# A change to a kernel

A Trainium2 kernel in raw Bass. Each change is traced through the code before it is run; then its result is given, and at the end why.

## The inputs

From the reference program:

~~~python
kernel_name = 'mk_perceiver_d2_seqx_r4_09e98b'
~~~

The reference program's inputs, by name, type and shape:

~~~text
x: float32 [8, 64, 256]
ctx_1024: float32 [8, 1024, 256]
fside_Bx16xSxS2_0: float32 [8, 16, 64, 1024]
L0_xattn_Wq: float32 [256, 256]
L0_xattn_Wk: float32 [256, 256]
L0_xattn_Wv: float32 [256, 256]
L0_xattn_Wo: float32 [256, 256]
L0_xattn_W1: float32 [1024, 256]
L0_xattn_b1: float32 [1024]
L0_xattn_W2: float32 [256, 1024]
L0_xattn_b2: float32 [256]
L0_xattn_g1: float32 [256]
L0_xattn_be1: float32 [256]
L0_xattn_g2: float32 [256]
L0_xattn_be2: float32 [256]
L0_attn_Ww: float32 [256, 256]
L0_attn_Wr: float32 [256, 256]
L0_attn_decay: float32 [4]
L0_attn_log_alpha: float32 [4]
L0_ffn_Wg: float32 [8, 256, 1024]
L0_ffn_Wu: float32 [8, 256, 1024]
L0_ffn_Wd: float32 [8, 1024, 256]
L1_xattn_Wq: float32 [256, 1024]
L1_xattn_Wkv: float32 [256, 2048]
L1_xattn_Wout: float32 [1024, 256]
L1_xattn_bout: float32 [256]
L1_attn_W_qkv: float32 [768, 256]
L1_attn_W_proj: float32 [256, 256]
L1_attn_b_proj: float32 [256]
L1_attn_ln_gamma: float32 [256]
L1_attn_ln_beta: float32 [256]
L1_attn_spatial_centers: float32 [256, 2]
L1_ffn_Wr: float32 [8, 256]
L1_ffn_br: float32 [8]
L1_ffn_W1: float32 [8, 1024, 256]
L1_ffn_b1: float32 [8, 1024]
L1_ffn_W2: float32 [8, 256, 1024]
L1_ffn_b2: float32 [8, 256]
~~~

## The kernel

This version passes the check below. Parts that the changes do not touch are left out, as marked.

~~~python
import numpy as np
import concourse.bass as bass
from concourse import mybir
from concourse.alu_op_type import AluOpType as ALU
F32 = mybir.dt.float32
F32R = mybir.dt.float32r
ACT = mybir.ActivationFunctionType
AX = mybir.AxisListType
P = 128
B, S, D = 8, 64, 256
TOK = B * S
NT = TOK // P
KC = D // P
KEYS = 1024
KT = KEYS // P
H, DK = 16, 16
FF, FC = 1024, 8
NEXP = 8
MH, MD = 4, 64
LEVELS = 6
XH, XD = 16, 64
GRP, GI = 8, 8
GM = KEYS // S
EPS = 1e-5
BIG = 1e30
def const_layout():
    p = np.arange(P)[:, None]
    c = np.arange(P)[None, :]
    c8 = np.arange(8)[None, :]
    i, j = c, p
    same = (i // S) == (j // S)
    parts = {
# ... lines 33 to 36 left out
        "half2": ((p % 32) // DK == np.arange(2)[None, :]),
        "group": np.where(p % GI == c % GI, 0.0, -BIG),
        "upper": same & (i > j),
        "dist": np.where(same & (i > j), i - j, 0),
        "low0": same & (p % 2 == 1) & (c == p - 1),
        "first": np.broadcast_to(8.0 - c8, (P, 8)),
        "rowsel": np.concatenate([np.broadcast_to(p == e, (P, P)) for e in range(NEXP)], 1),
    }
    for k in range(LEVELS):
        s = 2 ** k
        parts[f"up{k}"] = (i // (2 * s) == j // (2 * s)) & (i // s % 2 == 1) & (j // s % 2 == 0)
    at, where, cols = 0, {}, []
    for name, a in parts.items():
# ... lines 50 to 54 left out
CONST_AT, CONST = const_layout()
NVEC = 8
V_B2, V_G2, V_BE2, V_BOUT, V_BPROJ, V_LNG, V_LNB, V_RBR = range(NVEC)
TILES = [("V", n) for n in range(4)] + [("T", u, g) for u in range(6) for g in range(2)]
TILES += [("K", n) for n in range(4)] + [("T", u, g) for u in (6, 7) for g in range(2)]
def tile_bank(*tile):
    return 4 + TILES.index(tile) % 3
class Chain:
    def __init__(self, eng, sem):
        self.eng, self.sem, self.base, self.n = eng, sem, 0, 0
    def add(self, ins):
        self.n += 1
        return ins.then_inc(self.sem, 1)
    def sync(self):
        self.eng.wait_ge(self.sem, self.base + self.n)
    def step(self, ins):
        self.add(ins)
        self.sync()
    def enter(self, i, per):
        self.before, self.per = self.base + self.n, per
        self.base, self.n = i * per + self.before, 0
    def leave(self, times):
        assert self.n == self.per, self.n
        self.base, self.n = self.before + times * self.per, 0
def perceiver(nc, A, out):
    sems = {}
    def sem(name):
        if name not in sems:
            sems[name] = nc.alloc_semaphore(name)
        return sems[name]
    def sb(name, *shape):
        return nc.alloc_sbuf_tensor(name, [P, *shape], F32)
    consts = sb("consts", CONST.shape[1])
    x_tok = sb("x_tok", NT, D)
    xn_tok = sb("xn_tok", NT, D)
    y_tok = sb("y_tok", NT, D)
    tmp_tok = sb("tmp_tok", NT, D)
    xnT = sb("xnT", KC, TOK)
# ... lines 93 to 96 left out
    hT = sb("hT", FC, TOK)
    xnT_h = nc.alloc_sbuf_tensor("xnT_h", [P, KC, TOK], F32R)
    xnT_l = nc.alloc_sbuf_tensor("xnT_l", [P, KC, TOK], F32R)
    arena_base = nc.sbuf_base
    arena = sb("arena", 36000)
    PS = nc.alloc_psum_tensor("PS", [P, 8, 512], F32)
    def C(name):
        a, b = CONST_AT[name]
        return consts[:, a:b]
    class Carve:
        def __init__(self, at=0):
            self.at = at
        def __call__(self, *shape):
            n = int(np.prod(shape))
            v = arena[:, self.at:self.at + n]
            self.at += n
            assert self.at <= 36000, self.at
            if len(shape) == 1:
                return v
            names = "abcd"[:len(shape)]
            return v.rearrange(f"p ({' '.join(names)}) -> p {' '.join(names)}",
                               **{k: s for k, s in zip(names[1:], shape[1:])})
    def carve_r(carve, name, *shape):
        t = nc.alloc_sbuf_tensor_at(name, [P, *shape], F32R, offset=arena_base + 4 * carve.at)
        carve.at += int(np.prod(shape))
        assert carve.at <= 36000, carve.at
        return t
    def wide(ap):
        return ap.bitcast(F32)
    def bank(n, k=1):
        return PS[:, n:n + k, :].rearrange("p a b -> p (a b)")
    def bcast(ap, axis, shape):
        return ap.unsqueeze(axis).to_broadcast([ap.shape[0], *shape])
    def settle(eng, name):
        eng.sem_inc(sem(f"waited_{name}"), 1)
    stats = small[:, 0:24].rearrange("p (t s) -> p t s", t=NT)
    mv = small[:, 24:32].rearrange("p (t s) -> p t s", t=NT)
    var_eps, std, rstd = small[:, 32:36], small[:, 36:40], small[:, 40:44]
    zero8 = small[:, 64:64 + P]
# ... lines 136 to 142 left out
    ca.at = after_w
# ... lines 144 to 159 left out
    MT, IT, T, TT, CT, X = (cb(MH, NT, P) for _ in range(6))
# ... lines 161 to 164 left out
    CW = 6 * P
# ... lines 166 to 172 left out
    U = cd(KC, XH, TOK)
# ... lines 174 to 183 left out
    ve = ce(NT, D)
    Ze = ce(NT, H, S)
    Pz = ce(NT, H, P)
    PzT = ce(2, H, P)
    mxe, rse, rie = ce(NT, H), ce(NT, H), ce(NT, H)
    cf = Carve()
    wf1 = [cf(KC, FF) for _ in range(2)]
    wf2 = [cf(FC, D) for _ in range(2)]
    bf1 = [cf(FC) for _ in range(2)]
    wrt, b2f = cf(KC, NEXP), cf(D)
    rel = cf(2, TOK)
    logit, eq8, oh8 = cf(NT, NEXP), cf(NT, NEXP), cf(NT, NEXP)
    top = cf(NT)
    ohT = cf(TOK)
    chosen = cf(NEXP, TOK)
    def ln_dve(dve, ch, k, src, dst):
        for t in range(NT):
            ch.add(dve.bn_stats(stats[:, t, :], src[:, t, :]))
        ch.sync()
        for t in range(NT):
            ch.add(dve.bn_aggr(mv[:, t, :], stats[:, t, :]))
        ch.sync()
        dve.tensor_scalar_add(var_eps, mv[:, :, 1], EPS).then_inc(sem("ln_var"), 1)
        dve.wait_ge(sem("ln_std"), k)
        ch.step(dve.reciprocal(rstd, std))
        for t in range(NT):
            last = dve.tensor_scalar(dst[:, t, :], src[:, t, :], mv[:, t, 0:1], rstd[:, t:t + 1],
                                     ALU.subtract, ALU.mult)
            if t < NT - 1:
                ch.add(last)
        return last
    def ln_act(act, k):
        act.wait_ge(sem("ln_var"), k)
        act.activation(std, var_eps, ACT.Sqrt).then_inc(sem("ln_std"), 1)
    def tr_pe(pe, k, src, b0=0):
        pe.wait_ge(sem("tr_src"), k)
        for kc in range(KC):
            for t in range(NT):
                last = pe.transpose(PS[:, b0 + kc, t * P:(t + 1) * P],
                                    src[:, t, kc * P:(kc + 1) * P], C("ident"))
            last.then_inc(sem("tr_ps"), 1)
    def tr_dve(dve, k, dst, b0=0, affine=None):
        dve.wait_ge(sem("tr_ps"), 2 * k - 1)
        if affine:
            dve.tensor_scalar(dst[:, 0], bank(b0), cols[:, 0:1], cols[:, 2:3], ALU.mult,
                              ALU.add).then_inc(sem("tr_sb"), 1)
        else:
            dve.tensor_copy(dst[:, 0], bank(b0)).then_inc(sem("tr_sb"), 1)
    def tr_act(act, k, dst, b0=0, affine=None):
        act.wait_ge(sem("tr_ps"), 2 * k)
        if affine:
            act.activation(dst[:, 1], bank(b0 + 1), ACT.Identity, scale=cols[:, 1:2],
                           bias=cols[:, 3:4]).then_inc(sem("tr_sb"), 1)
        else:
            act.copy(dst[:, 1], bank(b0 + 1)).then_inc(sem("tr_sb"), 1)
    def split_act(act, k, b0=0):
        act.wait_ge(sem("tr_ps"), 2 * k)
        for kc in range(KC):
            act.copy(xnT_h[:, kc], bank(b0 + kc)).then_inc(sem("tr_h"), 1)
    def split_dve(dve, n, b0=0):
        for kc in range(KC):
            dve.wait_ge(sem("tr_h"), 2 * n + kc - 1)
            dve.tensor_tensor(xnT_l[:, kc], bank(b0 + kc), wide(xnT_h[:, kc]), ALU.subtract)\
               .then_inc(sem("tr_l"), 1)
    def mm3(pe, out, a, b, start=True, stop=True):
        pe.matmul(out, a[0], b[0], start=start, stop=False)
        pe.matmul(out, a[0], b[1], start=False, stop=False)
        return pe.matmul(out, a[1], b[0], start=False, stop=stop)
    def tok_mm(pe, lhsT, rhs, b0, s, n=D):
        kk = lhsT.shape[1]
        for t in range(NT):
            for k in range(kk):
                last = pe.matmul(PS[:, b0 + t // 2, (t % 2) * D:(t % 2) * D + n],
                                 lhsT[:, k, t * P:(t + 1) * P], rhs[:, k, 0:n],
                                 start=k == 0, stop=k == kk - 1)
            if t % 2:
                last.then_inc(s, 1)
    def two(ap, i):
        return ap[:, 2 * i:2 * i + 2, :].rearrange("p a b -> p (a b)")
    def vec(i):
        return bcast(vecs[:, i, :], 1, (2, D))
    def pair(ap, i):
        return ap[:, 2 * i:2 * i + 2, :]
    def bankpair(b):
        return PS[:, b, :].rearrange("p (a b) -> p a b", a=2)
    with nc.Block() as block:
        @block.sync
        def _(sp):
            sp.dma_start(x_tok[:], A["x"].rearrange("(t p) d -> p t d", p=P)).then_inc(sem("in_x"), 16)
            sp.dma_start(consts[:], A["consts"]).then_inc(sem("in_const"), 16)
            def w_in(dst, src, s):
                sp.dma_start(dst, src.rearrange("(k p) n -> p k n", p=P)).then_inc(sem(s), 16)
# ... lines 276 to 297 left out
            with sp.Fori(0, NEXP // 2) as i:
                for e2 in range(2):
                    sp.wait_ge(sem("c_wl"), i * 16 + 8 * e2 + 8)
                    settle(sp, "sp")
                    sp.dma_start(stage[e2], A["wall"][bass.ds(i * 2 + e2, 1)].rearrange("a p c n -> p (a c) n"))\
                      .then_inc(sem(f"c_w{e2}"), 16)
            sp.wait_ge(sem("x_tok"), 3)
            w_in(wq1, A["wq1"], "in_wq1")
            w_in(wkT1, A["wkT1"], "in_wk1")
            w_in(wv1, A["wv1"], "in_wvo1")
            w_in(wo1, A["wo1"], "in_wvo1")
            with sp.Fori(0, B) as b:
# ... lines 310 to 315 left out
                sp.dma_start(ctxG, A["ctxG"][bass.ds(b, 1)].rearrange("a p g n -> p (a g) n"))\
                  .then_inc(sem("d_ctxG"), 16)
            sp.wait_ge(sem("x_tok"), 4)
            w_in(wqkv, A["wqkv"], "in_wqkv")
            w_in(wproj, A["wproj"], "in_wproj")
            sp.wait_ge(sem("x_tok"), 5)
            w_in(wrt, A["wrt"], "in_wrt")
            sp.dma_start(b2f[0:NEXP], A["b2f"]).then_inc(sem("in_wrt"), 16)
            with sp.Fori(0, NEXP // 2) as i:
                for e2 in range(2):
                    sp.wait_ge(sem(f"f_wfree{e2}"), i + 1)
                    settle(sp, "sp")
                    e = bass.ds(i * 2 + e2, 1)
                    for dst, src in ((wf1, "w1f"), (wf2, "w2f")):
                        sp.dma_start(dst[e2], A[src][e].rearrange("a (k p) n -> p (a k) n", p=P))\
                          .then_inc(sem(f"f_w{e2}"), 16)
                    sp.dma_start(bf1[e2], A["b1f"][e].rearrange("a p n -> (a p) n"))\
                      .then_inc(sem(f"f_w{e2}"), 16)
            sp.wait_ge(sem("x_tok"), 6)
            sp.dma_start(out.rearrange("(t p) d -> p t d", p=P), x_tok[:]).then_inc(sem("stored"), 16)
            sp.wait_ge(sem("stored"), 16)
        @block.tensor
        def _(pe):
            pe.sem_inc(sem("a_tps"), 16)
            for e2 in range(2):
                pe.sem_inc(sem(f"f_wfree{e2}"), 1)
            pe.sem_inc(sem("d_sim"), 1)
            pe.sem_inc(sem("d_w"), 1)
            pe.sem_inc(sem("c_dn"), 4)
            pe.sem_inc(sem("f_dn"), 4)
            pe.wait_ge(sem("in_const"), 16)
            tr_pe(pe, 1, xn_tok)
            pe.wait_ge(sem("in_wq0"), 16)
            pe.wait_ge(sem("tr_sb"), 2)
            for mo in range(KC):
                for ki in range(KC):
                    last = pe.matmul(bank(2 + mo), wq0[:, ki, mo * P:(mo + 1) * P], xnT[:, ki],
                                     start=ki == 0, stop=ki == KC - 1)
                last.then_inc(sem("a_qps"), 1)
            def tile_free(b, *tile, keys=True):
                at = TILES.index(tile)
                back = 3
                while not keys and TILES[at - back][0] == "K":
                    back += 3
                old, ob = TILES[at - back], b if at >= back else b - 1
                if old[0] == "V":
                    pe.wait_ge(sem("a_vev"), ob * 4 + old[1] + 1)
                elif old[0] == "K":
                    pe.wait_ge(sem("a_kl"), (ob + 1) * 4 + old[1] + 1)
                else:
                    pe.wait_ge(sem(f"a_tev{old[2]}"), ob * 8 + old[1] + 3)
            def keys(b, free=lambda n: None):
                pe.wait_ge(sem("a_cl"), b * 2 + 3)
                for n in range(4):
                    free(n)
                    for ki in range(KC):
                        w, c = slice((n // 2) * P, (n // 2 + 1) * P), slice((n % 2) * 512, (n % 2 + 1) * 512)
                        last = mm3(pe, bank(tile_bank("K", n)), (wk_h[:, ki, w], wk_l[:, ki, w]),
                                   (ctx_h[:, ki, c], ctx_l[:, ki, c]), ki == 0, ki == KC - 1)
                    last.then_inc(sem("a_kps"), 1)
            def weighted(b, kc):
                for g in range(2):
                    pe.wait_ge(sem(f"a_tev{g}"), b * 8 + 4 * kc + 6)
                pe.wait_ge(sem("a_ot"), b * 2 + kc + 1)
                for kt in range(KT):
                    for j in range(4):
# ... lines 382 to 390 left out
                def scores(u):
                    if u % 4 == 0:
                        pe.wait_ge(sem("a_kl"), b * 4 + (2 if u < 4 else 4))
                        pe.wait_ge(sem("a_qz"), b * 4 + (2 if u < 4 else 4))
                    pe.wait_ge(sem("a_z"), b * 8 + u + 1)
                    kc, j = u // 4, u % 4
                    q = [t[:, kc, 2 * j:2 * j + 2, :].rearrange("p a b -> p (a b)") for t in (qz_h, qz_l)]
                    for half in range(2):
                        c = slice(half * 512, (half + 1) * 512)
                        last = mm3(pe, bank(2 * (u % 2) + half), q, (kT_h[:, kc, c], kT_l[:, kc, c]))
                    last.then_inc(sem("a_s"), 1)
                def transposes(u):
                    pe.wait_ge(sem("a_exp"), b * 8 + u + 1)
                    for g in range(2):
                        tile_free(b, "T", u, g, keys=not last_batch)
                        n = tile_bank("T", u, g)
                        for c in range(4):
                            last = pe.transpose(PS[:, n, c * P:(c + 1) * P],
                                                ring[:, u, (4 * g + c) * P:(4 * g + c + 1) * P], C("ident"))
                        last.then_inc(sem("a_tps"), 1)
# ... lines 411 to 435 left out
            def first_free(n):
                if n == 3:
                    pe.wait_ge(sem("a_kl"), 1)
# ... lines 439 to 517 left out
                def down(s):
                    pe.wait_ge(sem("c_hl"), i * 16 + s + 1)
                    for t in range(NT):
                        tk = slice(t * P, (t + 1) * P)
                        last = mm3(pe, PS[:, 4 + t, 0:D], (h_h[:, s % 4, tk], h_l[:, s % 4, tk]),
                                   (w_h[:, s % 4, 4 * P:], w_l[:, s % 4, 4 * P:]), False, False)
                    last.then_inc(sem("c_dn"), 1)
# ... lines 525 to 545 left out
            def q_mm(c):
                if c >= 2:
                    pe.wait_ge(sem("d_qa"), c - 1)
                    pe.wait_ge(sem("d_qd"), c - 1)
                for ki in range(KC):
                    last = pe.matmul(bank(c % 2), wq1[:, ki, c * P:(c + 1) * P], xnT[:, ki],
                                     start=ki == 0, stop=ki == KC - 1)
                last.then_inc(sem("d_q"), 1)
# ... lines 554 to 645 left out
            pe.wait_ge(sem("in_wrt"), 32)
            for t in range(NT):
                for ki in range(KC):
                    last = pe.matmul(PS[:, 2, t * NEXP:(t + 1) * NEXP], xnT[:, ki, t * P:(t + 1) * P],
                                     wrt[:, ki, :], start=ki == 0, stop=ki == KC - 1)
            last.then_inc(sem("f_log"), 1)
            pe.wait_ge(sem("f_oh"), 1)
            for t in range(NT):
                last = pe.transpose(PS[0:NEXP, 3, t * P:(t + 1) * P], oh8[:, t, :], C("ident"))
            last.then_inc(sem("f_oht"), 1)
            pe.wait_ge(sem("f_ohs"), 1)
            for e in range(NEXP):
                if e >= 2:
                    pe.wait_ge(sem("f_ch"), e - 1)
                a, _ = CONST_AT["rowsel"]
                pe.matmul(bank(e % 2), consts[0:NEXP, a + e * P:a + (e + 1) * P], ohT[0:NEXP],
                          start=True, stop=True).then_inc(sem("f_sel"), 1)
            pe.wait_ge(sem("f_ch"), NEXP)
            for t in range(NT):
                pe.matmul(PS[:, 4 + t, 0:D], ohT[0:NEXP, t * P:(t + 1) * P], b2f[0:NEXP],
                          start=True, stop=False)
            with pe.Fori(0, NEXP // 2) as i:
                def down(s):
                    pe.wait_ge(sem("f_hd"), i * 16 + s + 5)
                    for t in range(NT):
                        last = pe.matmul(PS[:, 4 + t, 0:D], hT[:, s % 4, t * P:(t + 1) * P],
                                         wf2[s // 8][:, s % 8, :], start=False, stop=False)
                    last.then_inc(sem("f_dn"), 1)
                    if s % 8 == 7:
                        pe.drain().then_inc(sem(f"f_wfree{s // 8}"), 1)
                for s in range(16):
                    e2, c = s // 8, s % 8
                    if c == 0:
                        pe.wait_ge(sem(f"f_w{e2}"), i * 48 + 48)
                    pe.wait_ge(sem("f_hd"), i * 16 + s + 1)
                    for ki in range(KC):
                        last = pe.matmul(bank(s % 4), wf1[e2][:, ki, c * P:(c + 1) * P], xnT[:, ki],
                                         start=ki == 0, stop=ki == KC - 1)
                    last.then_inc(sem("f_up"), 1)
                    if s >= 2:
                        down(s - 2)
                down(14)
                down(15)
            for t in range(NT):
                last = pe.matmul(PS[:, 4 + t, 0:D], zero8[0:NEXP], b2f[0:NEXP], start=False, stop=True)
            last.then_inc(sem("f_done"), 1)
        @block.scalar
        def _(act):
            act.sem_inc(sem("a_tev1"), 2)
            ln_act(act, 1)
            tr_act(act, 1, xnT)
# ... lines 697 to 699 left out
            for mo in range(KC):
                act.wait_ge(sem("a_qsb"), mo + 1)
                act.copy(q_h[:, mo], qT0[:, mo]).then_inc(sem("a_qh"), 1)
            act.wait_ge(sem("in_wkv0"), 32)
            act.copy(wk_h[:], wk0).then_inc(sem("a_wkvh"), 1)
            act.copy(wv_h[:], wv0).then_inc(sem("a_wkvh"), 1)
            def context(b, ki):
                act.wait_ge(sem("a_ctx_in"), b * 16 + 16)
                act.copy(ctx_h[:, ki], ctxT0[:, ki]).then_inc(sem("a_ch"), 1)
            def keys(b):
                for n in range(4):
                    act.wait_ge(sem("a_kps"), b * 4 + n + 1)
                    act.copy(kT_h[:, n // 2, (n % 2) * 512:(n % 2 + 1) * 512], bank(tile_bank("K", n)))\
                       .then_inc(sem("a_kh"), 1)
            def batch(b, last_batch=False):
                def exps(u):
                    act.wait_ge(sem("a_z"), b * 8 + u + 3)
                    act.activation(ring[:, u, :], ring[:, u, :], ACT.Exp, bias=nmax0[:, u:u + 1], scale=-1.0,
                                   accum_out=rsum0[:, u:u + 1]).then_inc(sem("a_exp"), 1)
                def evac(u):
                    act.wait_ge(sem("a_tps"), b * 16 + 2 * u + 18)
                    act.copy(pT[:, u % 4, 4:8, :].rearrange("p a b -> p (a b)"), bank(tile_bank("T", u, 1)))\
                       .then_inc(sem("a_tev1"), 1)
# ... lines 723 to 782 left out
            def weights(i, s):
                if s % 8 == 0:
                    act.wait_ge(sem(f"c_w{s // 8 % 2}"), (i + s // 16) * 16 + 16)
                act.wait_ge(sem("c_dn"), i * 16 + s + 1)
                act.copy(w_h[:, s % 4, :], stage[s // 8 % 2][:, s % 8, :]).then_inc(sem("c_wh"), 1)
            def experts(i, last_two=False):
                for s in range(16):
                    act.wait_ge(sem("c_g"), i * 16 + s + 1)
                    act.activation(sg[:, s % 2, :], bank(s % 2), ACT.Silu).then_inc(sem("c_sg"), 1)
                    if not (last_two and s >= 14):
                        weights(i, s + 2)
                    act.wait_ge(sem("c_hd"), i * 16 + s + 3)
                    act.wait_ge(sem("c_dn"), i * 16 + s + 1)
                    act.copy(h_h[:, s % 4, :], hm[:, s % 2, :]).then_inc(sem("c_hh"), 1)
# ... lines 797 to 804 left out
            for c in range(FC):
# ... lines 806 to 812 left out
                for h2 in range(2):
                    act.wait_ge(sem("d_u1"), 2 * c + h2 + 1)
                    act.copy(U[:, 1, 2 * c + h2, :], bank(3 + 2 * h2)).then_inc(sem("d_ue1"), 1)
            with act.Fori(0, B) as b:
                for hf in range(2):
                    act.wait_ge(sem("d_z"), b * 2 + hf + 1)
                    act.activation(Z[:, hf], Z[:, hf], ACT.Exp).then_inc(sem("d_e"), 1)
                for hf in range(2):
                    act.wait_ge(sem("d_t"), b * 2 + hf + 1)
                    act.copy(PTx[:, hf].rearrange("p a b -> p (a b)"), bank(2 + hf)).then_inc(sem("d_te"), 1)
                for hf in range(2):
                    act.wait_ge(sem("d_w"), b * 4 + hf * 2 + 3)
# ... lines 825 to 827 left out
            for c in range(FC):
                act.wait_ge(sem("d_o"), c + 1)
                act.copy(hT[:, c, :], bank(c % 2)).then_inc(sem("d_oe"), 1)
            ln_act(act, 7)
            tr_act(act, 8, xnT)
# ... lines 833 to 835 left out
            for i in range(2):
                act.wait_ge(sem("e_v"), i + 1)
                act.copy(two(ve, i), bank(6 + i)).then_inc(sem("e_qsb"), 1)
            for n in range(2 * NT):
                act.wait_ge(sem("e_z"), n + 1)
# ... lines 841 to 844 left out
                act.copy(PzT[:, n // 4 % 2, 4 * (n % 4):4 * (n % 4) + 4, :].rearrange("p a b -> p (a b)"),
                         bank(n % 4)).then_inc(sem("e_te"), 1)
            tr_act(act, 9, aT)
            ln_act(act, 8)
            ln_act(act, 9)
            tr_act(act, 10, xnT)
            act.wait_ge(sem("f_oht"), 1)
            act.copy(ohT[0:NEXP], PS[0:NEXP, 3, :]).then_inc(sem("f_ohs"), 1)
            for e in range(NEXP):
                act.wait_ge(sem("f_sel"), e + 1)
                act.copy(chosen[:, e, :], bank(e % 2)).then_inc(sem("f_ch"), 1)
            with act.Fori(0, NEXP // 2) as i:
                for s in range(16):
                    if s % 8 == 0:
                        act.wait_ge(sem(f"f_w{s // 8}"), i * 48 + 48)
                    act.wait_ge(sem("f_up"), i * 16 + s + 1)
                    act.wait_ge(sem("f_hd"), i * 16 + s + 3)
                    act.activation(rel[:, s % 2, :], bank(s % 4), ACT.Relu, bias=bf1[s // 8][:, s % 8:s % 8 + 1])\
                       .then_inc(sem("f_rel"), 1)
        @block.vector
        def _(dve):
            ch = Chain(dve, sem("dve_own"))
            dve.sem_inc(sem("a_z"), 2)
            dve.sem_inc(sem("a_tev0"), 2)
            dve.sem_inc(sem("a_ot"), 1)
            dve.sem_inc(sem("c_hd"), 2)
            dve.sem_inc(sem("a_cl"), 1)
            dve.sem_inc(sem("c_wl"), 16)
            dve.sem_inc(sem("f_hd"), 4)
            dve.memset(zero8, 0.0).then_inc(sem("c_zero"), 1)
            dve.wait_ge(sem("in_x"), 16)
            ln_dve(dve, ch, 1, x_tok, xn_tok).then_inc(sem("tr_src"), 1)
            tr_dve(dve, 1, xnT)
            def context(b, ki):
                dve.wait_ge(sem("a_ch"), b * 2 + ki + 1)
                dve.tensor_tensor(ctx_l[:, ki], ctxT0[:, ki], wide(ctx_h[:, ki]), ALU.subtract)\
                   .then_inc(sem("a_cl"), 1)
            def keys(b, also=lambda n: None):
                for n in range(4):
                    c = slice((n % 2) * 512, (n % 2 + 1) * 512)
                    dve.wait_ge(sem("a_kh"), b * 4 + n + 1)
                    dve.tensor_tensor(kT_l[:, n // 2, c], bank(tile_bank("K", n)), wide(kT_h[:, n // 2, c]),
                                      ALU.subtract).then_inc(sem("a_kl"), 1)
                    also(n)
            def queries(b, n):
                part, z = ((q_h, qz_h), (q_l, qz_l))[n % 2]
                dve.tensor_tensor(z[:, n // 2], bcast(wide(part[:, n // 2, bass.ds(b * S, S)]), 1, (8, S)),
                                  bcast(C("head8"), 2, (8, S)), ALU.mult).then_inc(sem("a_qz"), 1)
            def inverse(b, kc):
                dve.wait_ge(sem("a_exp"), b * 8 + 4 * kc + 4)
                ch.step(dve.reciprocal(rinv0, rsum0[:, 4 * kc:4 * kc + 4]))
                dve.tensor_tensor(rdiag, bcast(rinv0, 2, (4, 32)), bcast(C("pair32"), 1, (4, 32)),
                                  ALU.mult).then_inc(sem("a_rl"), 1)
            def outputs(b, kc):
                dve.wait_ge(sem("a_pv"), b * 2 + kc + 1)
                ch.step(dve.tensor_scalar(osel, PS[:, 7, 0:S], C("half2")[:, 0:1], None, ALU.mult))
                ch.step(dve.scalar_tensor_tensor(osel2, PS[:, 7, S:2 * S], C("half2")[:, 1:2], osel,
                                                 ALU.mult, ALU.add))
                dve.tensor_tensor(aT[:, kc, bass.ds(b * S, S)], osel2, PS[:, 7, P:P + S], ALU.mult)\
                   .then_inc(sem("a_ot"), 1)
            def batch(b, first=False, last_batch=False):
                def scores(u):
                    dve.wait_ge(sem("a_s"), b * 8 + u + 1)
                    dve.wait_ge(sem(f"a_bias_in{u}"), b * 16 + 16)
                    if not last_batch:
                        settle(dve, "dve")
                    dve.tensor_tensor_reduce(out=ring[:, u, :], in0=bank(2 * (u % 2), 2), in1=ring[:, u, :],
                                             scale=-1.0, scalar=3e38, op0=ALU.add, op1=ALU.min,
                                             accum_out=nmax0[:, u:u + 1]).then_inc(sem("a_z"), 1)
                def evac(u):
                    dve.wait_ge(sem("a_tps"), b * 16 + 2 * u + 17)
                    dve.tensor_copy(pT[:, u % 4, 0:4, :].rearrange("p a b -> p (a b)"), bank(tile_bank("T", u, 0)))\
                       .then_inc(sem("a_tev0"), 1)
# ... lines 918 to 975 left out
            dve.tensor_tensor(x_tok[:], x_tok[:], y_tok[:], ALU.add).then_inc(sem("x_tok"), 1)
            dve.wait_ge(sem("x_tok"), 1)
# ... lines 978 to 1010 left out
                ch.add(dve.tensor_tensor(T[:, h], tiles(C("ident")), T[:, h], ALU.subtract))
                ch.step(dve.tensor_tensor(TT[:, h], MT[:, h], tiles(C("up0")), ALU.mult))
                ch.step(dve.tensor_tensor(TT[:, h], tiles(C("ident")), TT[:, h], ALU.subtract))
# ... lines 1014 to 1041 left out
            dve.sem_inc(sem("x_tok"), 1)
            ln_dve(dve, ch, 5, x_tok, xn_tok).then_inc(sem("tr_src"), 1)
            def weights(i, s):
                dve.wait_ge(sem("c_wh"), i * 16 + s + 1)
                dve.tensor_tensor(w_l[:, s % 4, :], stage[s // 8 % 2][:, s % 8, :], wide(w_h[:, s % 4, :]),
                                  ALU.subtract).then_inc(sem("c_wl"), 1)
            def experts(i, last_two=False):
                for s in range(16):
                    dve.wait_ge(sem("c_sg"), i * 16 + s + 1)
                    dve.wait_ge(sem("c_u"), i * 16 + s + 1)
                    dve.tensor_tensor(hm[:, s % 2, :], bank(2 + s % 2), sg[:, s % 2, :], ALU.mult)\
                       .then_inc(sem("c_hd"), 1)
                    if not (last_two and s >= 14):
                        weights(i, s + 2)
                    dve.wait_ge(sem("c_hh"), i * 16 + s + 1)
                    dve.tensor_tensor(h_l[:, s % 4, :], hm[:, s % 2, :], wide(h_h[:, s % 4, :]), ALU.subtract)\
                       .then_inc(sem("c_hl"), 1)
# ... lines 1059 to 1068 left out
            dve.sem_inc(sem("x_tok"), 1)
# ... lines 1070 to 1118 left out
            dve.sem_inc(sem("x_tok"), 1)
# ... lines 1120 to 1159 left out
            dve.sem_inc(sem("x_tok"), 1)
            ln_dve(dve, ch, 9, x_tok, xn_tok).then_inc(sem("tr_src"), 1)
            tr_dve(dve, 10, xnT)
            dve.wait_ge(sem("f_log"), 1)
            router_b = bcast(vecs[:, V_RBR, 0:NEXP], 1, (NT, NEXP))
            ch.step(dve.tensor_tensor(logit, PS[:, 2, 0:NT * NEXP].rearrange("p (t e) -> p t e", t=NT), router_b,
                                      ALU.add))
            ch.step(dve.reduce_max(top, logit, axis=AX.X))
            ch.step(dve.tensor_tensor(eq8, logit, bcast(top, 2, (NT, NEXP)), ALU.is_equal))
            ch.step(dve.tensor_tensor(eq8, eq8, bcast(C("first"), 1, (NT, NEXP)), ALU.mult))
            ch.step(dve.reduce_max(top, eq8, axis=AX.X))
            dve.tensor_tensor(oh8, eq8, bcast(top, 2, (NT, NEXP)), ALU.is_equal).then_inc(sem("f_oh"), 1)
            dve.wait_ge(sem("f_ch"), NEXP)
            with dve.Fori(0, NEXP // 2) as i:
                for s in range(16):
                    dve.wait_ge(sem("f_rel"), i * 16 + s + 1)
                    dve.wait_ge(sem("f_dn"), i * 16 + s + 1)
                    dve.tensor_tensor(hT[:, s % 4, :], rel[:, s % 2, :],
                                      chosen[:, bass.ds(i * 2 + s // 8, 1), :].rearrange("p a n -> p (a n)"), ALU.mult)\
                       .then_inc(sem("f_hd"), 1)
            dve.wait_ge(sem("f_done"), 1)
            for t in range(NT):
                ch.add(dve.tensor_tensor(x_tok[:, t, :], PS[:, 4 + t, 0:D], x_tok[:, t, :], ALU.add))
            ch.sync()
            dve.sem_inc(sem("x_tok"), 1)
def kernel(**inputs):
    import concourse.bacc as bacc
    from concourse.bass_utils import run_bass_kernel_spmd as run
    a = {k: np.asarray(v) for k, v in inputs.items()}
    t = lambda k: np.ascontiguousarray(a[k].T)
    ctx = a["ctx_1024"]
    cols = np.concatenate([
        a["L0_xattn_g1"].reshape(KC, P).T, a["L0_xattn_be1"].reshape(KC, P).T,
        a["L0_xattn_b1"].reshape(FC, P).T,
        np.broadcast_to(a["L0_attn_decay"], (P, MH)), np.broadcast_to(a["L0_attn_log_alpha"], (P, MH))], 1)
    vecs = np.zeros((NVEC, D), np.float32)
    for i, k in enumerate(["L0_xattn_b2", "L0_xattn_g2", "L0_xattn_be2", "L1_xattn_bout", "L1_attn_b_proj",
                           "L1_attn_ln_gamma", "L1_attn_ln_beta"]):
        vecs[i] = a[k]
    vecs[V_RBR, :NEXP] = a["L1_ffn_br"]
    arrays = {
        "x": a["x"].reshape(TOK, D), "bias": a["fside_Bx16xSxS2_0"], "consts": CONST,
        "ctxT": ctx.transpose(0, 2, 1),
        "ctxG": ctx.reshape(B, GM, GRP, GI, D).transpose(0, 1, 3, 2, 4).reshape(B, P, GRP, D),
        "wq0": t("L0_xattn_Wq"), "wk0": t("L0_xattn_Wk"), "wv0": t("L0_xattn_Wv"), "wo0": t("L0_xattn_Wo"),
        "w1_0": t("L0_xattn_W1"), "w2_0": t("L0_xattn_W2"), "ww": t("L0_attn_Ww"), "wr": t("L0_attn_Wr"),
        "wall": np.concatenate(
            [a[k].reshape(NEXP, KC, P, FC, P).transpose(0, 2, 3, 1, 4).reshape(NEXP, P, FC, KC * P)
             for k in ("L0_ffn_Wg", "L0_ffn_Wu")]
            + [a["L0_ffn_Wd"].reshape(NEXP, FC, P, D).transpose(0, 2, 1, 3)], 3),
        "wq1": a["L1_xattn_Wq"], "wkT1": a["L1_xattn_Wkv"][:, :XH * XD].T, "wv1": a["L1_xattn_Wkv"][:, XH * XD:],
        "wo1": a["L1_xattn_Wout"], "wqkv": t("L1_attn_W_qkv"), "wproj": t("L1_attn_W_proj"),
        "wrt": t("L1_ffn_Wr"), "b2f": a["L1_ffn_b2"],
        "w1f": a["L1_ffn_W1"].transpose(0, 2, 1), "w2f": a["L1_ffn_W2"].transpose(0, 2, 1),
        "b1f": a["L1_ffn_b1"].reshape(NEXP, FC, P).transpose(0, 2, 1),
        "cols": cols, "vecs": vecs,
    }
    nc = bacc.Bacc("TRN2", target_bir_lowering=False, num_devices=1)
    A, sent = {}, {}
    for k, v in arrays.items():
        v = np.ascontiguousarray(v)
        sent[f"in_{k}"] = v
        A[k] = nc.dram_tensor(f"in_{k}", v.shape, mybir.dt.from_np(v.dtype), kind="ExternalInput").ap()
    out = nc.dram_tensor("out", (TOK, D), F32, kind="ExternalOutput").ap()
    perceiver(nc, A, out)
    r = run(nc, [sent], core_ids=[0])
    return r.results[0]["out"].reshape(B, S, D)
~~~

## The check

Each version is built for the chip and then run in the instruction-level simulator with its race detector on. The run must end, and the outputs must be finite and agree with the reference within bounds. A version can fail by a data race, a semaphore race, a deadlock, NaN or inf, wrong values, a read of memory that it has not written, or a refusal by the build. The simulator fills memory that was never written with NaN and refuses most reads of bytes that still belong to an earlier tile. The race detector takes semaphore waits and drains, with what follows from them, as order. Queue order serves between TensorE's matmuls and transposes, except in the row-tile case below; on another engine it does not order a compute instruction's write after an earlier compute instruction's read, whatever the distance. It also counts as data races, when nothing orders them, two engines on one PSUM bank and 32-partition quadrant, reads included; two matmuls from different row tiles of one tiling mode into one bank and quadrant; and two Pool instructions in which different Q7 cores both read or both write the same 16 partitions, the cores being counted from each operand's start partition. A wait on an engine's compute instruction covers its earlier compute instructions. Most reads of SBUF or PSUM bytes last written under another tensor's name are refused, padding included.

## Change 1, to the kernel above

~~~diff
--- before.py
+++ after.py
@@ -16,6 +16,8 @@
 H, DK = 16, 16
 FF, FC = 1024, 8
 NEXP = 8
+NB = NT + NEXP - 1
+ROW1 = KC * FF + FC * D + FC
 MH, MD = 4, 64
 LEVELS = 6
 XH, XD = 16, 64
@@ -40,7 +42,15 @@
         "dist": np.where(same & (i > j), i - j, 0),
         "low0": same & (p % 2 == 1) & (c == p - 1),
         "first": np.broadcast_to(8.0 - c8, (P, 8)),
-        "rowsel": np.concatenate([np.broadcast_to(p == e, (P, P)) for e in range(NEXP)], 1),
+        "ones": np.ones((P, P)),
+        "earlier": (p < c),
+        "column": np.broadcast_to(c, (P, P)),
+        "row": p,
+        "full": np.broadcast_to(P * np.arange(NT), (P, NT)),
+        "before": np.broadcast_to((P * (c8.T > c8)).reshape(1, -1), (P, NEXP * NEXP)),
+        "upto": np.broadcast_to((P * (c8.T >= c8)).reshape(1, -1), (P, NEXP * NEXP)),
+        "block": np.broadcast_to(P * np.arange(NB), (P, NB)),
+        "slot": p + P * np.arange(NB),
     }
     for k in range(LEVELS):
         s = 2 ** k
@@ -117,6 +127,7 @@
             return v.rearrange(f"p ({' '.join(names)}) -> p {' '.join(names)}",
                                **{k: s for k, s in zip(names[1:], shape[1:])})
     def carve_r(carve, name, *shape):
+        carve.at += -(arena_base // 4 + carve.at) % 8
         t = nc.alloc_sbuf_tensor_at(name, [P, *shape], F32R, offset=arena_base + 4 * carve.at)
         carve.at += int(np.prod(shape))
         assert carve.at <= 36000, carve.at
@@ -187,15 +198,29 @@
     PzT = ce(2, H, P)
     mxe, rse, rie = ce(NT, H), ce(NT, H), ce(NT, H)
     cf = Carve()
-    wf1 = [cf(KC, FF) for _ in range(2)]
-    wf2 = [cf(FC, D) for _ in range(2)]
-    bf1 = [cf(FC) for _ in range(2)]
+    wblk = cf(3, ROW1)
+    wf1 = [wblk[:, j, 0:KC * FF].rearrange("p (k n) -> p k n", k=KC) for j in range(3)]
+    wf2 = [wblk[:, j, KC * FF:KC * FF + FC * D].rearrange("p (k n) -> p k n", k=FC) for j in range(3)]
+    bf1 = [wblk[:, j, KC * FF + FC * D:] for j in range(3)]
     wrt, b2f = cf(KC, NEXP), cf(D)
-    rel = cf(2, TOK)
     logit, eq8, oh8 = cf(NT, NEXP), cf(NT, NEXP), cf(NT, NEXP)
     top = cf(NT)
-    ohT = cf(TOK)
-    chosen = cf(NEXP, TOK)
+    ohT8 = cf(TOK)
+    over, blocks8 = cf(NEXP, NT), cf(NEXP)
+    ends3, ends, starts3, starts = cf(NEXP, NEXP), cf(NEXP), cf(NEXP, NEXP), cf(NEXP)
+    ended, owner, owner_row = cf(NB, NEXP), cf(NB), cf(NB)
+    place3, place = cf(NT, NEXP), cf(NT)
+    rel_place = cf(NB, NT)
+    placed = cf(NT, P)
+    placeT = cf(TOK)
+    xg = cf(KC, P)
+    hb = cf(FC, P)
+    xn_h, xn_l = carve_r(cf, "xn_h", NT, D), carve_r(cf, "xn_l", NT, D)
+    pick = carve_r(cf, "pick", 3, NT, P)
+    pickT = carve_r(cf, "pickT", 3, TOK)
+    yb_h, yb_l = carve_r(cf, "yb_h", D), carve_r(cf, "yb_l", D)
+    rows = nc.alloc_sbuf_tensor_at("rows", [P, NB], mybir.dt.int32, offset=arena_base + 4 * cf.at)
+    cf(NB)
     def ln_dve(dve, ch, k, src, dst):
         for t in range(NT):
             ch.add(dve.bn_stats(stats[:, t, :], src[:, t, :]))
@@ -321,28 +346,24 @@
             sp.wait_ge(sem("x_tok"), 5)
             w_in(wrt, A["wrt"], "in_wrt")
             sp.dma_start(b2f[0:NEXP], A["b2f"]).then_inc(sem("in_wrt"), 16)
-            with sp.Fori(0, NEXP // 2) as i:
-                for e2 in range(2):
-                    sp.wait_ge(sem(f"f_wfree{e2}"), i + 1)
-                    settle(sp, "sp")
-                    e = bass.ds(i * 2 + e2, 1)
-                    for dst, src in ((wf1, "w1f"), (wf2, "w2f")):
-                        sp.dma_start(dst[e2], A[src][e].rearrange("a (k p) n -> p (a k) n", p=P))\
-                          .then_inc(sem(f"f_w{e2}"), 16)
-                    sp.dma_start(bf1[e2], A["b1f"][e].rearrange("a p n -> (a p) n"))\
-                      .then_inc(sem(f"f_w{e2}"), 16)
             sp.wait_ge(sem("x_tok"), 6)
             sp.dma_start(out.rearrange("(t p) d -> p t d", p=P), x_tok[:]).then_inc(sem("stored"), 16)
             sp.wait_ge(sem("stored"), 16)
+        @block.gpsimd
+        def _(pool):
+            pool.wait_ge(sem("f_rows"), 1)
+            for k in range(NB):
+                if k >= 3:
+                    pool.wait_ge(sem("f_dn"), k - 2)
+                pool.indirect_dma_start(wblk[:, k % 3, :], None, A["wf"],
+                                        bass.IndirectOffsetOnAxis(ap=rows[:, k:k + 1], axis=0))\
+                    .then_inc(sem(f"f_w{k % 3}"), 16)
         @block.tensor
         def _(pe):
             pe.sem_inc(sem("a_tps"), 16)
-            for e2 in range(2):
-                pe.sem_inc(sem(f"f_wfree{e2}"), 1)
             pe.sem_inc(sem("d_sim"), 1)
             pe.sem_inc(sem("d_w"), 1)
             pe.sem_inc(sem("c_dn"), 4)
-            pe.sem_inc(sem("f_dn"), 4)
             pe.wait_ge(sem("in_const"), 16)
             tr_pe(pe, 1, xn_tok)
             pe.wait_ge(sem("in_wq0"), 16)
@@ -649,45 +670,72 @@
                     last = pe.matmul(PS[:, 2, t * NEXP:(t + 1) * NEXP], xnT[:, ki, t * P:(t + 1) * P],
                                      wrt[:, ki, :], start=ki == 0, stop=ki == KC - 1)
             last.then_inc(sem("f_log"), 1)
-            pe.wait_ge(sem("f_oh"), 1)
+            pe.wait_ge(sem("f_oh8"), 1)
+            for t in range(NT + 1):
+                for t2 in range(min(t + 1, NT)):
+                    last = pe.matmul(PS[:, 4, t * NEXP:(t + 1) * NEXP], C("earlier" if t2 == t else "ones"),
+                                     oh8[:, t2, :], start=t2 == 0, stop=t2 == min(t, NT - 1))
+            last.then_inc(sem("f_count"), 1)
             for t in range(NT):
                 last = pe.transpose(PS[0:NEXP, 3, t * P:(t + 1) * P], oh8[:, t, :], C("ident"))
             last.then_inc(sem("f_oht"), 1)
+            def gather(k, j):
+                pe.wait_ge(sem("f_pick"), k + 1)
+                for kc in range(KC):
+                    for t in range(NT):
+                        for part in (xn_h, xn_l):
+                            last = pe.matmul(PS[:, 0, kc * P:(kc + 1) * P], part[:, t, kc * P:(kc + 1) * P],
+                                             pick[:, j, t, :], start=t == 0 and part is xn_h,
+                                             stop=t == NT - 1 and part is xn_l)
+                last.then_inc(sem("f_x"), 1)
+            def scatter(k, j):
+                pe.wait_ge(sem("f_yl"), k + 1)
+                pe.wait_ge(sem("f_pickT"), k + 1)
+                for t in range(NT):
+                    for part in (yb_h, yb_l):
+                        pe.matmul(PS[:, 6 + t // 2, (t % 2) * D:(t % 2 + 1) * D],
+                                  pickT[:, j, t * P:(t + 1) * P], part[:], start=False, stop=False)
+            def step(i, j, first=False, last_step=False):
+                k = i * 3 + j
+                pe.wait_ge(sem(f"f_w{j}"), i * 16 + 16)
+                pe.wait_ge(sem("f_xg"), k + 1)
+                for c in range(FC):
+                    for ki in range(KC):
+                        last = pe.matmul(PS[:, 1 + c // 4, (c % 4) * P:(c % 4 + 1) * P],
+                                         wf1[j][:, ki, c * P:(c + 1) * P], xg[:, ki, :],
+                                         start=ki == 0, stop=ki == KC - 1)
+                    if c % 4 == 3:
+                        last.then_inc(sem("f_upd" if c // 4 else "f_upa"), 1)
+                if not first:
+                    scatter(k - 1, (j + 2) % 3)
+                if not last_step:
+                    gather(k + 1, (j + 1) % 3)
+                for c in range(FC):
+                    pe.wait_ge(sem("f_hd" if c // 4 else "f_ha"), k * 4 + c % 4 + 1)
+                    last = pe.matmul(PS[:, 5, 0:D], hb[:, c, :], wf2[j][:, c, :], start=c == 0, stop=c == FC - 1)
+                last.then_inc(sem("f_dn"), 1)
+            pe.wait_ge(sem("f_xnl"), 1)
+            gather(0, 0)
+            pe.wait_ge(sem("f_placed"), 1)
+            pe.matmul(bank(4), C("ones"), placed.rearrange("p a b -> p (a b)"), start=True, stop=True)\
+              .then_inc(sem("f_place"), 1)
             pe.wait_ge(sem("f_ohs"), 1)
-            for e in range(NEXP):
-                if e >= 2:
-                    pe.wait_ge(sem("f_ch"), e - 1)
-                a, _ = CONST_AT["rowsel"]
-                pe.matmul(bank(e % 2), consts[0:NEXP, a + e * P:a + (e + 1) * P], ohT[0:NEXP],
-                          start=True, stop=True).then_inc(sem("f_sel"), 1)
-            pe.wait_ge(sem("f_ch"), NEXP)
             for t in range(NT):
-                pe.matmul(PS[:, 4 + t, 0:D], ohT[0:NEXP, t * P:(t + 1) * P], b2f[0:NEXP],
-                          start=True, stop=False)
-            with pe.Fori(0, NEXP // 2) as i:
-                def down(s):
-                    pe.wait_ge(sem("f_hd"), i * 16 + s + 5)
-                    for t in range(NT):
-                        last = pe.matmul(PS[:, 4 + t, 0:D], hT[:, s % 4, t * P:(t + 1) * P],
-                                         wf2[s // 8][:, s % 8, :], start=False, stop=False)
-                    last.then_inc(sem("f_dn"), 1)
-                    if s % 8 == 7:
-                        pe.drain().then_inc(sem(f"f_wfree{s // 8}"), 1)
-                for s in range(16):
-                    e2, c = s // 8, s % 8
-                    if c == 0:
-                        pe.wait_ge(sem(f"f_w{e2}"), i * 48 + 48)
-                    pe.wait_ge(sem("f_hd"), i * 16 + s + 1)
-                    for ki in range(KC):
-                        last = pe.matmul(bank(s % 4), wf1[e2][:, ki, c * P:(c + 1) * P], xnT[:, ki],
-                                         start=ki == 0, stop=ki == KC - 1)
-                    last.then_inc(sem("f_up"), 1)
-                    if s >= 2:
-                        down(s - 2)
-                down(14)
-                down(15)
-            for t in range(NT):
-                last = pe.matmul(PS[:, 4 + t, 0:D], zero8[0:NEXP], b2f[0:NEXP], start=False, stop=True)
+                if t % 2 == 0:
+                    pe.matmul(bank(6 + t // 2), zero8, two(xn_tok, 0), start=True, stop=False)
+                pe.matmul(PS[:, 6 + t // 2, (t % 2) * D:(t % 2 + 1) * D], ohT8[0:NEXP, t * P:(t + 1) * P],
+                          b2f[0:NEXP], start=False, stop=False)
+            step(0, 0, first=True)
+            step(0, 1)
+            step(0, 2)
+            with pe.Fori(1, NB // 3) as i:
+                for j in range(3):
+                    step(i, j)
+            step(NB // 3, 0)
+            step(NB // 3, 1, last_step=True)
+            scatter(NB - 1, 1)
+            for i in range(2):
+                last = pe.matmul(bank(6 + i), zero8, two(xn_tok, 0), start=False, stop=True)
             last.then_inc(sem("f_done"), 1)
         @block.scalar
         def _(act):
@@ -848,19 +896,39 @@
             ln_act(act, 8)
             ln_act(act, 9)
             tr_act(act, 10, xnT)
+            act.copy(xn_h[:].rearrange("p a b -> p (a b)"), xn_tok[:].rearrange("p a b -> p (a b)"))\
+               .then_inc(sem("f_xnh"), 1)
             act.wait_ge(sem("f_oht"), 1)
-            act.copy(ohT[0:NEXP], PS[0:NEXP, 3, :]).then_inc(sem("f_ohs"), 1)
-            for e in range(NEXP):
-                act.wait_ge(sem("f_sel"), e + 1)
-                act.copy(chosen[:, e, :], bank(e % 2)).then_inc(sem("f_ch"), 1)
-            with act.Fori(0, NEXP // 2) as i:
-                for s in range(16):
-                    if s % 8 == 0:
-                        act.wait_ge(sem(f"f_w{s // 8}"), i * 48 + 48)
-                    act.wait_ge(sem("f_up"), i * 16 + s + 1)
-                    act.wait_ge(sem("f_hd"), i * 16 + s + 3)
-                    act.activation(rel[:, s % 2, :], bank(s % 4), ACT.Relu, bias=bf1[s // 8][:, s % 8:s % 8 + 1])\
-                       .then_inc(sem("f_rel"), 1)
+            act.copy(ohT8[0:NEXP], PS[0:NEXP, 3, :]).then_inc(sem("f_ohs"), 1)
+            def tokens(k):
+                act.wait_ge(sem("f_x"), k + 1)
+                act.copy(xg.rearrange("p a b -> p (a b)"), PS[:, 0, 0:KC * P]).then_inc(sem("f_xg"), 1)
+            def result(k):
+                act.wait_ge(sem("f_dn"), k + 1)
+                act.copy(yb_h[:], PS[:, 5, 0:D]).then_inc(sem("f_yh"), 1)
+            def step(i, j, first=False, last_step=False):
+                k = i * 3 + j
+                if not first:
+                    result(k - 1)
+                act.wait_ge(sem(f"f_w{j}"), i * 16 + 16)
+                act.wait_ge(sem("f_upa"), k + 1)
+                for c in range(4):
+                    act.activation(hb[:, c, :], PS[:, 1, c * P:(c + 1) * P], ACT.Relu, bias=bf1[j][:, c:c + 1])\
+                       .then_inc(sem("f_ha"), 1)
+                if not last_step:
+                    tokens(k + 1)
+            tokens(0)
+            act.wait_ge(sem("f_place"), 1)
+            act.copy(placeT, bank(4)).then_inc(sem("f_placeT"), 1)
+            step(0, 0, first=True)
+            step(0, 1)
+            step(0, 2)
+            with act.Fori(1, NB // 3) as i:
+                for j in range(3):
+                    step(i, j)
+            step(NB // 3, 0)
+            step(NB // 3, 1, last_step=True)
+            result(NB - 1)
         @block.vector
         def _(dve):
             ch = Chain(dve, sem("dve_own"))
@@ -870,7 +938,6 @@
             dve.sem_inc(sem("c_hd"), 2)
             dve.sem_inc(sem("a_cl"), 1)
             dve.sem_inc(sem("c_wl"), 16)
-            dve.sem_inc(sem("f_hd"), 4)
             dve.memset(zero8, 0.0).then_inc(sem("c_zero"), 1)
             dve.wait_ge(sem("in_x"), 16)
             ln_dve(dve, ch, 1, x_tok, xn_tok).then_inc(sem("tr_src"), 1)
@@ -1168,18 +1235,68 @@
             ch.step(dve.tensor_tensor(eq8, logit, bcast(top, 2, (NT, NEXP)), ALU.is_equal))
             ch.step(dve.tensor_tensor(eq8, eq8, bcast(C("first"), 1, (NT, NEXP)), ALU.mult))
             ch.step(dve.reduce_max(top, eq8, axis=AX.X))
-            dve.tensor_tensor(oh8, eq8, bcast(top, 2, (NT, NEXP)), ALU.is_equal).then_inc(sem("f_oh"), 1)
-            dve.wait_ge(sem("f_ch"), NEXP)
-            with dve.Fori(0, NEXP // 2) as i:
-                for s in range(16):
-                    dve.wait_ge(sem("f_rel"), i * 16 + s + 1)
-                    dve.wait_ge(sem("f_dn"), i * 16 + s + 1)
-                    dve.tensor_tensor(hT[:, s % 4, :], rel[:, s % 2, :],
-                                      chosen[:, bass.ds(i * 2 + s // 8, 1), :].rearrange("p a n -> p (a n)"), ALU.mult)\
-                       .then_inc(sem("f_hd"), 1)
+            dve.tensor_tensor(oh8, eq8, bcast(top, 2, (NT, NEXP)), ALU.is_equal).then_inc(sem("f_oh8"), 1)
+            dve.wait_ge(sem("f_xnh"), 1)
+            dve.tensor_tensor(xn_l[:], xn_tok[:], wide(xn_h[:]), ALU.subtract).then_inc(sem("f_xnl"), 1)
+            dve.wait_ge(sem("f_count"), 1)
+            ch.step(dve.tensor_tensor(over, bcast(PS[:, 4, NT * NEXP:(NT + 1) * NEXP], 2, (NEXP, NT)),
+                                      bcast(C("full"), 1, (NEXP, NT)), ALU.is_gt))
+            ch.step(dve.reduce_sum(blocks8, over, axis=AX.X))
+            square = lambda ap: ap.rearrange("p (a b) -> p a b", a=NEXP)
+            ch.add(dve.tensor_tensor(ends3, bcast(blocks8, 1, (NEXP, NEXP)), square(C("upto")), ALU.mult))
+            ch.step(dve.tensor_tensor(starts3, bcast(blocks8, 1, (NEXP, NEXP)), square(C("before")), ALU.mult))
+            ch.add(dve.reduce_sum(ends, ends3, axis=AX.X))
+            ch.step(dve.reduce_sum(starts, starts3, axis=AX.X))
+            ch.add(dve.tensor_tensor(ended, bcast(ends, 1, (NB, NEXP)), bcast(C("block"), 2, (NB, NEXP)), ALU.is_le))
+            ch.step(dve.tensor_tensor(place3, PS[:, 4, 0:NT * NEXP].rearrange("p (t e) -> p t e", t=NT),
+                                      bcast(starts, 1, (NT, NEXP)), ALU.add))
+            ch.add(dve.reduce_sum(owner, ended, axis=AX.X))
+            ch.step(dve.tensor_tensor(place3, place3, oh8, ALU.mult))
+            ch.step(dve.tensor_scalar(owner, owner, float(NEXP - 1), float(P), ALU.min, ALU.mult))
+            ch.step(dve.tensor_scalar(owner_row, owner, C("row")[:, 0:1], None, ALU.add))
+            dve.tensor_copy(rows[:], owner_row).then_inc(sem("f_rows"), 1)
+            ch.step(dve.reduce_sum(place, place3, axis=AX.X))
+            ch.step(dve.tensor_tensor(rel_place, bcast(place, 1, (NB, NT)), bcast(C("block"), 2, (NB, NT)),
+                                      ALU.subtract))
+            def picks(k, j):
+                dve.tensor_tensor(pick[:, j], bcast(C("column"), 1, (NT, P)),
+                                  bcast(rel_place[:, bass.ds(k, 1), :].rearrange("p a t -> p (a t)"), 2, (NT, P)),
+                                  ALU.is_equal).then_inc(sem("f_pick"), 1)
+            def picksT(k, j):
+                dve.tensor_tensor(pickT[:, j, :], placeT, C("slot")[:, bass.ds(k, 1)].to_broadcast([P, TOK]),
+                                  ALU.is_equal).then_inc(sem("f_pickT"), 1)
+            def result(k):
+                dve.wait_ge(sem("f_yh"), k + 1)
+                dve.tensor_tensor(yb_l[:], PS[:, 5, 0:D], wide(yb_h[:]), ALU.subtract).then_inc(sem("f_yl"), 1)
+            def step(i, j, first=False, last_steps=False):
+                k = i * 3 + j
+                if not first:
+                    result(k - 1)
+                dve.wait_ge(sem(f"f_w{j}"), i * 16 + 16)
+                dve.wait_ge(sem("f_upd"), k + 1)
+                for c in range(4):
+                    dve.tensor_scalar(hb[:, 4 + c, :], PS[:, 2, c * P:(c + 1) * P], bf1[j][:, 4 + c:5 + c], 0.0,
+                                      ALU.add, ALU.max).then_inc(sem("f_hd"), 1)
+                if not last_steps:
+                    picks(k + 2, (j + 2) % 3)
+                picksT(k, j)
+            picks(0, 0)
+            dve.tensor_tensor(placed, bcast(C("ident"), 1, (NT, P)), bcast(place, 2, (NT, P)), ALU.mult)\
+               .then_inc(sem("f_placed"), 1)
+            picks(1, 1)
+            dve.wait_ge(sem("f_placeT"), 1)
+            step(0, 0, first=True)
+            step(0, 1)
+            step(0, 2)
+            with dve.Fori(1, NB // 3) as i:
+                for j in range(3):
+                    step(i, j)
+            step(NB // 3, 0, last_steps=True)
+            step(NB // 3, 1, last_steps=True)
+            result(NB - 1)
             dve.wait_ge(sem("f_done"), 1)
-            for t in range(NT):
-                ch.add(dve.tensor_tensor(x_tok[:, t, :], PS[:, 4 + t, 0:D], x_tok[:, t, :], ALU.add))
+            for i in range(2):
+                ch.add(dve.tensor_tensor(two(x_tok, i), bank(6 + i), two(x_tok, i), ALU.add))
             ch.sync()
             dve.sem_inc(sem("x_tok"), 1)
 def kernel(**inputs):
@@ -1210,8 +1327,10 @@
         "wq1": a["L1_xattn_Wq"], "wkT1": a["L1_xattn_Wkv"][:, :XH * XD].T, "wv1": a["L1_xattn_Wkv"][:, XH * XD:],
         "wo1": a["L1_xattn_Wout"], "wqkv": t("L1_attn_W_qkv"), "wproj": t("L1_attn_W_proj"),
         "wrt": t("L1_ffn_Wr"), "b2f": a["L1_ffn_b2"],
-        "w1f": a["L1_ffn_W1"].transpose(0, 2, 1), "w2f": a["L1_ffn_W2"].transpose(0, 2, 1),
-        "b1f": a["L1_ffn_b1"].reshape(NEXP, FC, P).transpose(0, 2, 1),
+        "wf": np.concatenate(
+            [a["L1_ffn_W1"].reshape(NEXP, FF, KC, P).transpose(0, 3, 2, 1).reshape(NEXP * P, KC * FF),
+             a["L1_ffn_W2"].reshape(NEXP, D, FC, P).transpose(0, 3, 2, 1).reshape(NEXP * P, FC * D),
+             a["L1_ffn_b1"].reshape(NEXP, FC, P).transpose(0, 2, 1).reshape(NEXP * P, FC)], 1),
         "cols": cols, "vecs": vecs,
     }
     nc = bacc.Bacc("TRN2", target_bir_lowering=False, num_devices=1)
~~~

### Trace

1. Inventory, in diff order.
- `NB = NT + NEXP - 1` = 11; `ROW1` = 2048 + 2048 + 8 = 4104.
- Constants: `rowsel` (1024 columns) goes; `ones`, `earlier`, `column`, `row`, `full`, `before`, `upto`, `block`, `slot` come, 539 columns.
- `carve_r` rounds its start up to 32 bytes.
- The `cf` arena is laid out anew: `wblk` with three slots, masks, `xg`, `hb`, F32R `xn_h/l`, `pick`, `pickT`, `yb_h/l`, and int32 `rows`.
- SP loses the expert loads; a Pool block gathers `wf` rows into `wblk[:, k % 3]`, with `f_w0..2`, `f_rows`, `f_dn`.
- PE: the seeds of `f_wfree` and `f_dn` go; counts in bank 4, gather in 0, up in 1 and 2, down in 5, accumulation in 6 and 7.
- ACT: `xn_h`, `ohT8`, `xg`, `placeT`, `yb_h`, half of `hb`. DVE: the `f_hd` seed goes; routing arithmetic, masks, `yb_l`, the other half of `hb`, final add.
- Host: `wf` replaces `w1f`, `w2f`, `b1f`.

2. Space. `consts` shrinks by 485 words. `cf` holds 12312 words of weights plus roughly 9400 of the rest, far below 36000. For the earlier phases `carve_r` adds at most 7 words a call; their totals are in left-out lines, guarded by an assert, and cannot be formed. `-(x) % 8` is the non-negative padding in Python, so the start does round up.

3. Are the constants shaped rightly? `(P * (c8.T > c8)).reshape(1, -1)` is 64 wide, entry [e, e2] = 128 where e > e2. `upto` uses >=. `slot` is [P,1] + [11] = [P,11]. `earlier[p, c] = p < c` used as lhsT gives each output token c the number of earlier tokens. The concatenation in `const_layout` is partly left out; printed entries broadcast to P rows.

4. Routing values. Counts: group t runs t2 = 0..min(t,3), with `earlier` at t2 == t; t = 4 sums four `ones` products, the totals. The groups share bank 4 with start on each first product. Starting one clears bits only, and each earlier group is complete, so its data stands. `over` tests total > 0, 128, 256, 384, whose sum is the ceiling. At most (512 + 8·127)/128 = 11.9, hence 11 blocks: NB suffices. `ended` counts experts with end <= 128k, which is the owner; `min` 7 caps empty blocks. `owner*128 + p` indexes `wf` rows 0..1023, in bounds.

5. Is `wf` arranged as the views expect? The old loads imply W1 is [e, FF, D]; reshape (E,FF,KC,P), transpose (0,3,2,1) gives [e,p,kc,ff], matching `wf1` "p (k n)". W2 becomes [e,p,fc,D]; b1 becomes [e,p,fc]. All match.

6. DVE chain. Does `place3 * oh8` read `oh8` without a sync, as `oh8` increments only `f_oh8`? PE waits `f_oh8` before the counts, and DVE waits `f_count`. Ordered. `ends3`/`starts3` are an add and a step, so one sync covers both; likewise `ends`/`starts`, `ended`/`place3`, `owner`/`place3`. `rows` is read only by Pool after `f_rows`. `place` and `rel_place` are stepped before `picks(0,0)`.

7. Trip counts. Peeled k = 0,1,2; `Fori(1, 3)` gives k = 3..8; then `step(3,0)` = 9 and `step(3,1)` = 10. DVE picks: 0 and 1 up front, k+2 for k = 0..8, ending at 10. Gathers: 0 up front, k+1 for k = 0..9. Scatters: k-1 in steps 1..10, then 10. `result` on ACT and DVE: 0..9 inside the steps, 10 after.

8. Pool. k = 0,1,2 wait only `f_rows >= 1`. Old arena readers are covered: that increment follows DVE's `f_log` wait, which follows the last transposes and their evacuations. k = 3 waits `f_dn >= 1`; k = 10 waits 8, meaning block 7, slot 1, is done. Could ACT still read `bf1[j]`? PE's down of that block waited all four `f_ha` and `f_hd`, so no. `f_w{j}` has only one DMA in flight, and each wait at i*16+16 has passed before the next is issued. Indirect DMA belongs on Pool, and the argument order fits out, out_offset, in_, in_offset.

9. PE start. `gather(0,0)` writes bank 0, last read by `tr_dve` 10; it waits `f_pick >= 1`, later on DVE. Bank 4 is rewritten by the place product after `f_placed`, issued after DVE's `place3` read and its sync. Bank 2 held logits; DVE read them before `f_pick`. Bank 1 was read by `tr_act` 10; `f_xg >= 1` is later on ACT. Each is closed.

10. Middle trip k = 4 (i=1, j=1). PE waits `f_w1 >= 32`, `f_xg >= 5`, writes banks 1 and 2; step 3's down waited `f_ha`, `f_hd` to 16, so ACT and DVE have left them. `scatter(3, 0)` waits `f_yl >= 4`, `f_pickT >= 4`. `gather(5, 2)` waits `f_pick >= 6`, given by DVE step 3's `picks(5, 2)`. Down into bank 5 follows `f_yl >= 4`, which covers ACT's copy through `f_yh` and DVE's own read. Bank 5 is closed.

11. Overwrites in the same trip. ACT `yb_h`: `f_dn >= 4` covers `scatter(2)`, which itself waited `f_yl >= 3`. DVE `yb_l` waits `f_yh >= 4`, behind the same point. `hb` halves: both engines stand behind `f_dn >= 4`. `xg`: `tokens(5)` waits `f_x >= 6`, issued after step 4's up products. `picks(6, 0)` replaces block 3's mask, read in PE step 2; `f_upd >= 5` covers it. `picksT(4, 1)` replaces block 1's, read by PE step 2; also covered.

12. Deadlock at the edges? Preamble: DVE waits `f_xnh`, from ACT after the transpose; ACT then waits `f_oht`, which PE gives without `f_xnl`. PE `gather(0)` needs `f_xnl` and `f_pick`; ACT `tokens(0)` follows; `f_placed` precedes `f_place`, then `f_placeT` releases DVE. In step k, up precedes ACT and DVE work, and `f_yl` comes from `result(k-1)` at their step head, needing only `f_dn >= k`. The last step omits the gather and `tokens` alike. No cycle.

13. Accumulation. `zero8` times `two(xn_tok, 0)` covers 512 columns with start, setting every bit of banks 6 and 7; the bias and all scatters use start=False. `zero8` was memset on all partitions and `xn_tok` is finite. Does K=8 beside K=128 break the row-tile rule? The old code put the same two shapes into banks 4 to 7, and the check names only tiles of one tiling mode. `placeT` sums one nonzero per column, at most 1407, exact in fp32. Empty blocks give finite results masked by a zero `pickT`.

14. Names. `xn_h`, `xn_l`, `pick`, `pickT`, `yb_h`, `yb_l` and `rows` are each written under their own names before their reads; `wblk` rows are fully written by the DMA. The padding words are never read. Final add: token tile t sits at bank 6+t//2, half t%2, matching `two(x_tok, i)`.

15. Weighing. No fault was found. The riskiest access is the Pool gather reusing a `wblk` slot; `pool.wait_ge(sem("f_dn"), k - 2)` closes it. The remaining doubt lies in left-out layouts shifted by `carve_r` and in builder acceptance of the indirect gather. The forecast is a pass.

Verdict before the run: it passes the check (chance of passing: 80 in 100).

### Result

The version passed the check.

## Why change 1 passed

A near version failed with a data race:

~~~text
PsumBankConflict: PSUM bank conflict (core 0): Activation READ(PS) and the earlier PE WRITE(PS) both use PSUM bank 1, partitions 0-31, and nothing orders them: the earlier instruction is PE instruction #4695 and engine Activation is only synchronized with PE instructions through #4687.
Prior Instruction I-2832 :  PE Matmult out=[dt.float32@PS_set+768:[[4096, 128], [1, 128]]] in=[dt.float32@arena_set+14722:[[36000, 128], [1, 128]], dt.float32@arena_set+1280:[[36000, 128], [1, 128]]] start_tensor_calc=False stop_tensor_calc=True tile_size=(128, 128) tile_position=(0, 0)  update:S[f_upa]++1
[cut]
~~~

From that version to this one:

~~~diff
--- before.py
+++ after.py
@@ -700,17 +700,18 @@
                 pe.wait_ge(sem(f"f_w{j}"), i * 16 + 16)
                 pe.wait_ge(sem("f_xg"), k + 1)
-                for c in (0, 4, 1, 5, 2, 6, 3, 7):
+                for c in range(FC):
                     for ki in range(KC):
                         last = pe.matmul(PS[:, 1 + c // 4, (c % 4) * P:(c % 4 + 1) * P],
                                          wf1[j][:, ki, c * P:(c + 1) * P], xg[:, ki, :],
                                          start=ki == 0, stop=ki == KC - 1)
-                    last.then_inc(sem("f_upd" if c // 4 else "f_upa"), 1)
+                    if c % 4 == 3:
+                        last.then_inc(sem("f_upd" if c // 4 else "f_upa"), 1)
                 if not first:
                     scatter(k - 1, (j + 2) % 3)
                 if not last_step:
                     gather(k + 1, (j + 1) % 3)
-                for n, c in enumerate((0, 4, 1, 5, 2, 6, 3, 7)):
+                for c in range(FC):
                     pe.wait_ge(sem("f_hd" if c // 4 else "f_ha"), k * 4 + c % 4 + 1)
-                    last = pe.matmul(PS[:, 5, 0:D], hb[:, c, :], wf2[j][:, c, :], start=n == 0, stop=n == FC - 1)
+                    last = pe.matmul(PS[:, 5, 0:D], hb[:, c, :], wf2[j][:, c, :], start=c == 0, stop=c == FC - 1)
                 last.then_inc(sem("f_dn"), 1)
             pe.wait_ge(sem("f_xnl"), 1)
@@ -911,6 +912,6 @@
                     result(k - 1)
                 act.wait_ge(sem(f"f_w{j}"), i * 16 + 16)
+                act.wait_ge(sem("f_upa"), k + 1)
                 for c in range(4):
-                    act.wait_ge(sem("f_upa"), k * 4 + c + 1)
                     act.activation(hb[:, c, :], PS[:, 1, c * P:(c + 1) * P], ACT.Relu, bias=bf1[j][:, c:c + 1])\
                        .then_inc(sem("f_ha"), 1)
@@ -1273,6 +1274,6 @@
                     result(k - 1)
                 dve.wait_ge(sem(f"f_w{j}"), i * 16 + 16)
+                dve.wait_ge(sem("f_upd"), k + 1)
                 for c in range(4):
-                    dve.wait_ge(sem("f_upd"), k * 4 + c + 1)
                     dve.tensor_scalar(hb[:, 4 + c, :], PS[:, 2, c * P:(c + 1) * P], bf1[j][:, 4 + c:5 + c], 0.0,
                                       ALU.add, ALU.max).then_inc(sem("f_hd"), 1)
~~~

The place most easily broken is the hand-over of banks 1 and 2 inside one step. The deciding rule, stated in the check, the message and the Trainium skill's PSUM page, goes by bank and 32-partition quadrant: another address in the same bank still conflicts.

Here PE runs `for c in range(FC)`, so chunks 0 to 3 fill bank 1 and 4 to 7 fill bank 2. `if c % 4 == 3:` gives a single increment per bank. ACT waits `f_upa` at k + 1, after the last bank 1 write; PE then writes bank 2, while DVE holds off until `f_upd` reaches k + 1. PE's next writes to both banks follow the down products, which wait for all of `f_ha` and `f_hd`.

The near version alternated banks, `(0, 4, 1, 5, 2, 6, 3, 7)`, incremented per chunk and let ACT read at `k * 4 + c + 1`. Its message names a PE write at `PS_set+768`, which is 512 + 256: bank 1, chunk 2. That Matmult updates `f_upa` and is #4695, while ACT is synchronized only through #4687. The message does not print the ACT read. If each matmul call is one PE instruction, eight back from the end of chunk 2 is the last matmul of chunk 0, since chunks 4, 1, 5 and 2 take two each, and the read is of chunk 0. DVE on bank 2 had the same pattern; the message does not show it.

The trace in hindsight. The forecast was right, but no step stated what decided it. Step 10 closes banks 1 and 2 only against the previous step's readers, and step 12 says "up precedes ACT and DVE work" with no look at ACT reading bank 1 while PE continues. The single increment after chunk 3 was never named, and step 15 put the risk on the Pool gather instead.

Recounted: the rest of `cf` is 9205 words before padding, against "roughly 9400".

Step 13 closed K=8 beside K=128 partly on the old code; the pass settles it for the checker only, and a chip was not run. The doubts in step 15 over `carve_r` layouts, which rested on left-out lines, and over acceptance of the indirect gather are settled for the build.

To carry over. When a PE loop fills a PSUM bank in chunks that another engine drains, check that the increment the reader waits for follows PE's last write to that bank in the round, not just the chunk read.
